# Final mix of the expert results: uneven chunks and a per-chunk split of tiles between engines

A Trainium2 kernel in raw Bass, reviewed for correctness before it was run.

## The reference

~~~python
import numpy as np
import jax
import jax.numpy as jnp
def _softmax(x, axis=-1):
    return jax.nn.softmax(x, axis=axis)
def _gelu(x):
    return jax.nn.gelu(x, approximate=True)
def _silu(x):
    return jax.nn.silu(x)
def _sigmoid(x):
    return jax.nn.sigmoid(x)
def _layernorm(x, axis=-1, eps=1e-05):
    m = jnp.mean(x, axis=axis, keepdims=True)
    v = jnp.var(x, axis=axis, keepdims=True)
    return (x - m) / jnp.sqrt(v + eps)
def _scatter_add(tgt, idx, src, axis=0):
    return tgt.at[idx].add(src)
def _segment_sum(src, seg, n):
    return jax.ops.segment_sum(src, seg, n)
kernel_name = 'mk_vit_tower_d1_tok_img512_r4_1a7c7f'
def setup_inputs(seed: int=0):
    np.random.seed(seed)
    _w = jnp.asarray
    def _rec_inputs():
        import jax
        import jax.numpy as jnp
        _rk = jax.random.key(seed)
        x = -0.000392918 + 0.999932 * jax.random.normal(jax.random.fold_in(_rk, 1), (32, 1, 128, 128), jnp.float32)
        return x
    x = _rec_inputs()
    def _L0_tok_setup():
        import math
        import jax, jax.numpy as jnp
        import numpy as np
        PW = PH = 16
        EMB = 128
        HID = 128
        B, H, W = (64, 128, 128)
        L = H // PW * (W // PH)
        SIGMA_ZERO = 0.1
        def _f_noise(x):
            return jnp.sign(x) * jnp.sqrt(jnp.abs(x))
        def _noisy_linear(x, w, b, sw, sb, eps_in, eps_out):
            ei = _f_noise(eps_in)
            eo = _f_noise(eps_out)
            w_n = w + sw * (eo[:, None] * ei[None, :])
            b_n = b + sb * eo
            return x @ w_n.T + b_n
        def _unfold_patches(x):
            b = x.shape[0]
            p = x.reshape(b, H // PW, PW, W // PH, PH)
            p = p.transpose(0, 1, 3, 2, 4)
            return p.reshape(b, L, PW * PH)
        def _pos_encoding(x):
            pos = jnp.arange(L, dtype=jnp.float32)[:, None]
            div = jnp.exp(jnp.arange(0, EMB, 2, dtype=jnp.float32) * (-math.log(10000.0) / EMB))
            ang = pos * div
            pe = jnp.stack([jnp.sin(ang), jnp.cos(ang)], axis=-1).reshape(L, EMB)
            return x + pe[None, :, :]
        key = jax.random.key(seed)
        ks = jax.random.split(key, 12)
        in_f = PW * PH
        sig = SIGMA_ZERO / math.sqrt(in_f)
        bnd1 = 1.0 / math.sqrt(in_f)
        bnd3 = 1.0 / math.sqrt(HID)
        u = lambda k, shape, bnd: jax.random.uniform(k, shape, jnp.float32, -bnd, bnd)
        return {'inputs': jax.random.normal(ks[0], (B, 1, H, W), jnp.float32), 'W1_w': u(ks[1], (HID, in_f), bnd1), 'W1_b': u(ks[2], (HID,), bnd1), 'W1_sw': jnp.full((HID, in_f), sig, jnp.float32), 'W1_sb': jnp.full((HID,), sig, jnp.float32), 'W2_w': u(ks[3], (HID, in_f), bnd1), 'W2_b': u(ks[4], (HID,), bnd1), 'W2_sw': jnp.full((HID, in_f), sig, jnp.float32), 'W2_sb': jnp.full((HID,), sig, jnp.float32), 'W3_w': u(ks[5], (EMB, HID), bnd3), 'W3_b': u(ks[6], (EMB,), bnd3), 'eps_in1': jax.random.normal(ks[7], (in_f,), jnp.float32), 'eps_out1': jax.random.normal(ks[8], (HID,), jnp.float32), 'eps_in2': jax.random.normal(ks[9], (in_f,), jnp.float32), 'eps_out2': jax.random.normal(ks[10], (HID,), jnp.float32)}
    _L0_tok_all = _L0_tok_setup()
    _L0_tok_in = {k: v for k, v in _L0_tok_all.items() if k in ('W1_w', 'W1_b', 'W1_sw', 'W1_sb', 'W2_w', 'W2_b', 'W2_sw', 'W2_sb', 'W3_w', 'W3_b', 'eps_in1', 'eps_out1', 'eps_in2', 'eps_out2')}
    del _L0_tok_all
    def _L0_attn_setup():
        import jax, jax.numpy as jnp
        import numpy as np
        INNER_DIM = 64
        HEAD_NUM = 8
        D_MODEL = 128
        key = jax.random.key(seed)
        k1, k2, k3 = jax.random.split(key, 3)
        x = jax.random.normal(k1, (4, 512, D_MODEL), dtype=jnp.float32)
        kernel = jax.random.uniform(k2, (3 * HEAD_NUM, D_MODEL, INNER_DIM), dtype=jnp.float32, minval=-0.05, maxval=0.05)
        head_kernel = jax.random.uniform(k3, (INNER_DIM * HEAD_NUM, D_MODEL), dtype=jnp.float32, minval=-0.05, maxval=0.05)
        return {'x': x, 'kernel': kernel, 'head_kernel': head_kernel}
    _L0_attn_all = _L0_attn_setup()
    _L0_attn_in = {k: v for k, v in _L0_attn_all.items() if k in ('kernel', 'head_kernel')}
    del _L0_attn_all
    def _L0_ffn_setup():
        import jax, jax.numpy as jnp
        import numpy as np
        D = 128
        E = 8
        K = 2
        EXP = 4
        LN_EPS = 1e-05
        key = jax.random.key(seed)
        ks = jax.random.split(key, 8)
        B, T = (8, 512)
        Dh = D * EXP
        x = jax.random.normal(ks[0], (B, T, D), dtype=jnp.float32)
        ln_g = jnp.ones((D,), dtype=jnp.float32)
        ln_b = jnp.zeros((D,), dtype=jnp.float32)
        lim_r = np.sqrt(6.0 / (D + E)).astype(np.float32)
        w_r = jax.random.uniform(ks[1], (E, D), dtype=jnp.float32, minval=-lim_r, maxval=lim_r)
        b_r = jnp.zeros((E,), dtype=jnp.float32)
        lim1 = np.sqrt(6.0 / (D + Dh)).astype(np.float32)
        W1 = jax.random.uniform(ks[2], (E, D, Dh), dtype=jnp.float32, minval=-lim1, maxval=lim1)
        b1 = jnp.zeros((E, Dh), dtype=jnp.float32)
        W2 = jax.random.uniform(ks[3], (E, Dh, D), dtype=jnp.float32, minval=-lim1, maxval=lim1)
        b2 = jnp.zeros((E, D), dtype=jnp.float32)
        return {'x': x, 'ln_g': ln_g, 'ln_b': ln_b, 'w_r': w_r, 'b_r': b_r, 'W1': W1, 'b1': b1, 'W2': W2, 'b2': b2}
    _L0_ffn_all = _L0_ffn_setup()
    _L0_ffn_in = {k: v for k, v in _L0_ffn_all.items() if k in ('ln_g', 'ln_b', 'w_r', 'b_r', 'W1', 'b1', 'W2', 'b2')}
    del _L0_ffn_all
    return {'x': x, 'L0_tok_W1_w': _L0_tok_in['W1_w'], 'L0_tok_W1_b': _L0_tok_in['W1_b'], 'L0_tok_W1_sw': _L0_tok_in['W1_sw'], 'L0_tok_W1_sb': _L0_tok_in['W1_sb'], 'L0_tok_W2_w': _L0_tok_in['W2_w'], 'L0_tok_W2_b': _L0_tok_in['W2_b'], 'L0_tok_W2_sw': _L0_tok_in['W2_sw'], 'L0_tok_W2_sb': _L0_tok_in['W2_sb'], 'L0_tok_W3_w': _L0_tok_in['W3_w'], 'L0_tok_W3_b': _L0_tok_in['W3_b'], 'L0_tok_eps_in1': _L0_tok_in['eps_in1'], 'L0_tok_eps_out1': _L0_tok_in['eps_out1'], 'L0_tok_eps_in2': _L0_tok_in['eps_in2'], 'L0_tok_eps_out2': _L0_tok_in['eps_out2'], 'L0_attn_kernel': _L0_attn_in['kernel'], 'L0_attn_head_kernel': _L0_attn_in['head_kernel'], 'L0_ffn_ln_g': _L0_ffn_in['ln_g'], 'L0_ffn_ln_b': _L0_ffn_in['ln_b'], 'L0_ffn_w_r': _L0_ffn_in['w_r'], 'L0_ffn_b_r': _L0_ffn_in['b_r'], 'L0_ffn_W1': _L0_ffn_in['W1'], 'L0_ffn_b1': _L0_ffn_in['b1'], 'L0_ffn_W2': _L0_ffn_in['W2'], 'L0_ffn_b2': _L0_ffn_in['b2']}
def reference(x, L0_tok_W1_w, L0_tok_W1_b, L0_tok_W1_sw, L0_tok_W1_sb, L0_tok_W2_w, L0_tok_W2_b, L0_tok_W2_sw, L0_tok_W2_sb, L0_tok_W3_w, L0_tok_W3_b, L0_tok_eps_in1, L0_tok_eps_out1, L0_tok_eps_in2, L0_tok_eps_out2, L0_attn_kernel, L0_attn_head_kernel, L0_ffn_ln_g, L0_ffn_ln_b, L0_ffn_w_r, L0_ffn_b_r, L0_ffn_W1, L0_ffn_b1, L0_ffn_W2, L0_ffn_b2):
    import jax
    import jax.numpy as jnp
    def _L0_tok_ref(inputs, W1_w, W1_b, W1_sw, W1_sb, W2_w, W2_b, W2_sw, W2_sb, W3_w, W3_b, eps_in1, eps_out1, eps_in2, eps_out2):
        import math
        import jax, jax.numpy as jnp
        import numpy as np
        PW = PH = 16
        EMB = 128
        HID = 128
        B, H, W = (64, 128, 128)
        L = H // PW * (W // PH)
        SIGMA_ZERO = 0.1
        def _f_noise(x):
            return jnp.sign(x) * jnp.sqrt(jnp.abs(x))
        def _noisy_linear(x, w, b, sw, sb, eps_in, eps_out):
            ei = _f_noise(eps_in)
            eo = _f_noise(eps_out)
            w_n = w + sw * (eo[:, None] * ei[None, :])
            b_n = b + sb * eo
            return x @ w_n.T + b_n
        def _unfold_patches(x):
            b = x.shape[0]
            p = x.reshape(b, H // PW, PW, W // PH, PH)
            p = p.transpose(0, 1, 3, 2, 4)
            return p.reshape(b, L, PW * PH)
        def _pos_encoding(x):
            pos = jnp.arange(L, dtype=jnp.float32)[:, None]
            div = jnp.exp(jnp.arange(0, EMB, 2, dtype=jnp.float32) * (-math.log(10000.0) / EMB))
            ang = pos * div
            pe = jnp.stack([jnp.sin(ang), jnp.cos(ang)], axis=-1).reshape(L, EMB)
            return x + pe[None, :, :]
        x = _unfold_patches(inputs)
        g = _noisy_linear(x, W1_w, W1_b, W1_sw, W1_sb, eps_in1, eps_out1)
        x_gate = g * jnp.tanh(jax.nn.softplus(g))
        x_inner = _noisy_linear(x, W2_w, W2_b, W2_sw, W2_sb, eps_in2, eps_out2)
        x = x_gate * x_inner
        x = x @ W3_w.T + W3_b
        return _pos_encoding(x)
    def _L0_attn_ref(x, kernel, head_kernel):
        import jax, jax.numpy as jnp
        import numpy as np
        INNER_DIM = 64
        HEAD_NUM = 8
        D_MODEL = 128
        H, K = (HEAD_NUM, INNER_DIM)
        w = kernel.reshape(H, 3, kernel.shape[1], K)
        wq, wk, wv = (w[:, 0], w[:, 1], w[:, 2])
        q = jnp.einsum('bsd,hdk->bhsk', x, wq)
        k = jnp.einsum('bsd,hdk->bhsk', x, wk)
        v = jnp.einsum('bsd,hdk->bhsk', x, wv)
        scores = jnp.einsum('bhsk,bhtk->bhst', q, k) / jnp.sqrt(jnp.asarray(K, x.dtype))
        probs = jax.nn.softmax(scores, axis=-1)
        o = jnp.einsum('bhst,bhtk->bhsk', probs, v)
        B, _, S, _ = o.shape
        concated = jnp.transpose(o, (0, 2, 1, 3)).reshape(B, S, H * K)
        return jnp.einsum('bse,ed->bsd', concated, head_kernel)
    def _L0_ffn_ref(x, ln_g, ln_b, w_r, b_r, W1, b1, W2, b2):
        import jax, jax.numpy as jnp
        import numpy as np
        D = 128
        E = 8
        K = 2
        EXP = 4
        LN_EPS = 1e-05
        B, T, d = x.shape
        mu = jnp.mean(x, axis=-1, keepdims=True)
        var = jnp.mean(jnp.square(x - mu), axis=-1, keepdims=True)
        h = (x - mu) * jax.lax.rsqrt(var + LN_EPS) * ln_g + ln_b
        logits = jnp.einsum('btd,ed->bte', h, w_r) + b_r
        topk_vals, topk_idx = jax.lax.top_k(logits, K)
        gates = jax.nn.softmax(topk_vals, axis=-1)
        hf = h.reshape(B * T, d)
        hid = jax.nn.gelu(jnp.einsum('nd,edf->nef', hf, W1) + b1, approximate=False)
        expert_stack = jnp.einsum('nef,efd->ned', hid, W2) + b2
        idx_flat = topk_idx.reshape(B * T, K)
        gates_flat = gates.reshape(B * T, K)
        gathered = jnp.take_along_axis(expert_stack, idx_flat[:, :, None], axis=1)
        mixed = jnp.sum(gathered * gates_flat[:, :, None], axis=1).reshape(B, T, d)
        return x + mixed
    h = _L0_tok_ref(x, L0_tok_W1_w, L0_tok_W1_b, L0_tok_W1_sw, L0_tok_W1_sb, L0_tok_W2_w, L0_tok_W2_b, L0_tok_W2_sw, L0_tok_W2_sb, L0_tok_W3_w, L0_tok_W3_b, L0_tok_eps_in1, L0_tok_eps_out1, L0_tok_eps_in2, L0_tok_eps_out2)
    h = h + _L0_attn_ref(_layernorm(h, axis=-1), L0_attn_kernel, L0_attn_head_kernel)
    h = h + _L0_ffn_ref(_layernorm(h, axis=-1), L0_ffn_ln_g, L0_ffn_ln_b, L0_ffn_w_r, L0_ffn_b_r, L0_ffn_W1, L0_ffn_b1, L0_ffn_W2, L0_ffn_b2)
    return h
_drawn_inputs = setup_inputs
def setup_inputs(seed=0):
    import zlib
    import numpy as np
    out = dict(_drawn_inputs(seed))
    spreads = {'L0_tok_W1_sw': (0.0062500000931322575, 0.6),
     'L0_tok_W1_sb': (0.0062500000931322575, 0.6),
     'L0_tok_W2_sw': (0.0062500000931322575, 0.6),
     'L0_tok_W2_sb': (0.0062500000931322575, 0.6),
     'L0_ffn_ln_g': (1.0, 0.2),
     'L0_ffn_ln_b': (0.0, 0.1),
     'L0_ffn_b_r': (0.0, 0.303),
     'L0_ffn_b1': (0.0, 0.1),
     'L0_ffn_b2': (0.0, 0.1)}
    factors = {'L0_tok_W1_b': 3.312, 'L0_tok_W2_b': 3.449}
    for name, (base, spread) in spreads.items():
        noise = np.random.default_rng([zlib.crc32(name.encode()), seed]).standard_normal(out[name].shape)
        drawn = base * np.exp(spread * noise) if base else spread * noise
        out[name] = jnp.asarray(drawn.astype(out[name].dtype))
    for name, factor in factors.items():
        out[name] = (out[name] * factor).astype(out[name].dtype)
    return out
~~~

## The kernel before

This version passed the check below.

Parts that the change does not touch are left out, as marked.

~~~python
from contextlib import ExitStack
import concourse.bass as bass
from concourse import mybir
F32 = mybir.dt.float32
BF16 = mybir.dt.bfloat16
I32 = mybir.dt.int32
U32 = mybir.dt.uint32
ALU = mybir.AluOpType
ACT = mybir.ActivationFunctionType
AX_X = mybir.AxisListType.X
P = 128
IMAGES, SIDE, PATCH = 32, 128, 16
L = (SIDE // PATCH) ** 2
D = 128
NTOK = IMAGES * L
HEADS, HD = 8, 64
PAIRS = HEADS // 2
EXPERTS, HID = 8, 512
FC = HID // P
GROUP = 256
GROUPS = NTOK // GROUP
TILES = GROUP // P
IPG = GROUP // L
IPT = P // L
BANK = 512
EPS = 1e-5
ROWLEN = D + 1
EXPERT_TILE = 256
TAIL = 2 * GROUP + EXPERT_TILE
REGION = NTOK + TAIL
IDLE_ROWS = EXPERTS * REGION
TAIL_ROWS = EXPERTS * TAIL
C_IDENT = 0
C_UPPER = C_IDENT + P
C_POS = C_UPPER + P
C_IOTA = C_POS + D
C_EBASE = C_IOTA + TILES * EXPERTS
C_DEST = C_EBASE + TILES * EXPERTS
C_STEP = C_DEST + 2 * TILES
C_BASE = C_STEP + EXPERTS
C_LOWER = C_BASE + EXPERTS
C_TAIL = C_LOWER + EXPERTS * EXPERTS
TAIL_R = TAIL // P
C_END = C_TAIL + EXPERTS * TAIL_R
T_W = 0
T_SW = T_W + 2 * 2 * P
T_EI = T_SW + 2 * 2 * P
T_VEC = T_EI + 4
T_W3 = T_VEC + 6
T_ROUTER = T_W3 + P
T_B1 = T_ROUTER + EXPERTS
T_END = T_B1 + EXPERTS * FC
R_EO = 0
R_B3 = R_EO + 2 * P
R_G = R_B3 + D
R_B = R_G + D
R_BR = R_B + D
R_B2 = R_BR + EXPERTS
R_END = R_B2 + EXPERTS * D
def constants():
# ... lines 61 to 71 left out
    c[:, C_IOTA:C_EBASE] = np.tile(np.arange(EXPERTS), TILES)
    c[:, C_EBASE:C_DEST] = np.tile(np.arange(EXPERTS) * REGION, TILES)
    for k in range(2):
        for i in range(TILES):
            c[:, C_DEST + k * TILES + i] = p + i * P + k * NTOK
    c[:, C_STEP:C_BASE] = np.arange(EXPERTS) * EXPERT_TILE
    c[:, C_BASE:C_LOWER] = np.arange(EXPERTS) * REGION - IDLE_ROWS
    c[:, C_LOWER:C_TAIL] = (np.arange(EXPERTS)[None, :] <= np.arange(EXPERTS)[:, None]).reshape(-1)
    for e in range(EXPERTS):
        for r in range(TAIL_R):
            c[:, C_TAIL + TAIL_R * e + r] = 2 * NTOK + e * TAIL + TAIL_R * p + r
    return c
def vit_tower(nc, patches, small, rows, attn, E_W1, E_W2, consts, out):
    rows_dram = nc.dram_tensor("expert_rows", [IDLE_ROWS + EXPERTS * EXPERT_TILE, ROWLEN], F32, kind="Internal").ap()
    mixed_dram = nc.dram_tensor("chosen_rows", [2 * NTOK + TAIL_ROWS, D], F32, kind="Internal").ap()
    ctx = ExitStack()
    with ctx:
        def sb(name, shape, dt=F32):
            return ctx.enter_context(nc.sbuf_tensor(name, shape, dt))
        def sem(name):
            return ctx.enter_context(nc.semaphore(name))
# ... lines 93 to 123 left out
        tail = sb("tail", [P, EXPERTS, TAIL_R, ROWLEN])
        xT = sb("xT", [P, 2, NTOK])
        gpre = sb("gpre", [P, GROUP])
        gclip = sb("gclip", [P, GROUP])
# ... lines 128 to 174 left out
        topf = sb("topf", [P, TILES, 2])
        diff = sb("diff", [P, NTOK // P])
        ediff = sb("ediff", [P, NTOK // P])
        eone = sb("eone", [P, NTOK // P])
        onehot = sb("onehot", [P, 2, TILES, EXPERTS])
        picks = sb("picks", [P, TILES, EXPERTS], BF16)
# ... lines 181 to 184 left out
        slot = sb("slot", [P, 2 * TILES], U32)
        gates = sb("gates", [P, 2, NTOK // P])
        cnt = sb("cnt", [P, 2, EXPERTS])
        over = sb("over", [P, EXPERTS, EXPERTS])
# ... lines 189 to 191 left out
        ends = sb("ends", [P, EXPERTS])
        first_rows_f = sb("first_rows_f", [P, EXPERTS])
        first_rows = sb("first_rows", [P, EXPERTS], I32)
        work_f = sb("work_f", [P, 3, EXPERTS])
        work = sb("work", [P, 3, EXPERTS], I32)
        fill = sb("fill", [P, EXPERTS], I32)
        ring = sb("ring", [P, 2, 2, ROWLEN])
        xe = [sb(f"xe{h}", [P, ROWLEN]) for h in range(2)]
        xeT = sb("xeT", [P, EXPERT_TILE])
        hid = sb("hid", [P, FC, EXPERT_TILE])
        idx_next = sb("idx_next", [P, 2], U32)
        idx_now = [sb(f"idx_now{h}", [P, 1], U32) for h in range(2)]
        ye = [sb(f"ye{h}", [P, D]) for h in range(2)]
        first = sb("first", [P, NTOK // P, D])
        second = sb("second", [P, NTOK // P, D])
        ps = ctx.enter_context(nc.psum_tensor("ps", [P, 8, BANK], F32))
        S_BANK, V_BANK, PT_BANK, O_BANK, Z_BANK, N_BANK = 0, 2, 3, 4, 5, 7
        VALUES_BANKS = (V_BANK, O_BANK)
        ROUTER_BANK, ROWS_BANK = PT_BANK, S_BANK + 1
        HID_BANKS, XET_BANK, Y_BANKS = (0, 1, 5, 6), N_BANK, (3, 4)
        names = """cst_in vec_in small_in w3_in eo_in rows_in attn_in x_in0 x_in1 x_in2 ew_in noise_a noise_step w_noise
            bias_ready posb bf_ready run0 tail_ready qkT_p qkTs
            embed_p gpre_ready up_ready clip_ready exp_ready num_ready den_ready log_ready rec_ready fac_step
            gu_ready gnu_ready mT_ready w3_p ln1_step ln1_ln ln1_guess xn_ready xnT_p xnT_ready
            z_p z_out s_p v_p vs_ready soft_max soft_sub soft_sum soft_rec e_ready prob_ready pt_p probT_ready pv_p
            o_ready wo_p h1_ready hh_ready hy_ready ln2_step ln2_ln ln2_guess send_step send_ready hft_p hfT_ready
            lg_p route_step gate_exp gate_step rank_p slot_ready scattered
            full_step rest_p rest_step rows_ready work_ready tail_out idle_out fill_p fill_step xe_in ring_free xe_ready xet_p xeT_ready hid_p
            hid_ready y_p ye_ready idx_step idx_ready0 idx_ready1 y_out0 y_out1 fin_in0 fin_in1 fin_in2 fin_in3 scaled mix_step mix_step_p out_done passed""".split()
        s = {n: sem(n) for n in names}
        def wait(eng, name, g, per=1, k=0):
            if isinstance(g, int) and g < 0:
                return
            eng.wait_ge(s[name], g * per + k + 1)
        LN1, LN2, ROUTE = 9, 11, 16
        def entry(eng, e, what, lo, hi):
            return eng.value_load(work[0:1, what, e:e + 1], min_val=lo, max_val=hi)
        def end_of(eng, e):
            if e == 0:
                eng.wait_ge(s["work_ready"], 1)
            return entry(eng, e, 0, EXPERTS, 6 * EXPERTS)
        def expert_steps(eng, step, between):
            ends = []
            def load(e):
                if e < EXPERTS:
                    ends.append(end_of(eng, e))
            for e in range(EXPERTS):
                step(e, e, (lambda: load(0)) if e == EXPERTS - 1 else (lambda: None))
                between(e)
            start = EXPERTS
            for e in range(EXPERTS):
                end = ends[e]
                with eng.Fori(start, end) as j:
                    step(e, j, lambda: load(e + 1))
                start = end
        def apart(eng):
            eng.sem_inc(s["passed"])
        def g_is(g, n):
            return isinstance(g, int) and g == n
        def g_is_last(g):
            return g_is(g, GROUPS - 1)
        FIRST_STEP, LOOP_FROM, LOOP_TO, LAST_STEP = -3, 2, GROUPS - 3, GROUPS - 1
        def rows_at(g):
            return V_BANK if g_is_last(g) else ROWS_BANK
        def router_at(g, col, width):
            bank, base = (V_BANK, GROUP) if g_is_last(g) else (ROUTER_BANK, 0)
            return ps[:, bank, base + col:base + col + width]
        def has(g):
            return not isinstance(g, int) or 0 <= g < GROUPS
        def all_steps(eng, step):
            for g in range(FIRST_STEP, LOOP_FROM):
                step(g)
            with eng.Fori(LOOP_FROM, LOOP_TO) as g:
                step(g)
            for g in range(LOOP_TO, LAST_STEP + 1):
                step(g)
        def h_at(g):
            return h_all[:, g, :, :] if isinstance(g, int) else \
                h_all[:].rearrange("p g i d -> p (g i) d")[:, bass.ds(g * TILES, TILES), :]
        def h_tile(g, i):
            return h_all[:, g, i, :] if isinstance(g, int) else \
                h_all[:].rearrange("p g i d -> p (g i d)")[:, bass.ds(g * (TILES * D) + i * D, D)]
        MIX, MIX_DVE = 4, 3
        def h_and_norm(t):
            return h_all[:, t // TILES, t % TILES, :]
        def ring_at(j):
            return ring[:].rearrange("p j h c -> p (j h) c")[:, bass.ds((j % 2) * 2, 2), :]
        def z_src(q):
            return ps[:, Z_BANK + (q + 1) % 2, :].rearrange("p (h b t) -> p h b t", h=2, b=IPG)
        def z_dst(q):
            return zs[:, :, 2 * q:2 * q + 2, :].rearrange("p b h t -> p h b t")
        block = ctx.enter_context(nc.Block())
        @block.sync
        def _(sp):
            def load_patches(n, a, b):
                sp.dma_start(xT[:, :, a:b], patches[:, :, a:b]).then_inc(s[f"x_in{n}"], 16)
            sp.dma_start(sm[:, T_EI:T_W3], small[:, T_EI:T_W3]).then_inc(s["vec_in"], 16)
            sp.dma_start(sm[:, T_W:T_EI], small[:, T_W:T_EI]).then_inc(s["small_in"], 16)
            load_patches(0, 0, GROUP)
            sp.dma_start(cst[:], consts).then_inc(s["cst_in"], 16)
            load_patches(1, GROUP, 4 * GROUP)
            sp.dma_start(sm[:, T_W3:T_END], small[:, T_W3:T_END]).then_inc(s["w3_in"], 16)
            sp.dma_start(at[:].rearrange("p a b c -> p (a b c)"), attn).then_inc(s["attn_in"], 16)
            sp.dma_start(row[:, R_B3:R_END], rows[R_B3:R_END].partition_broadcast(P)).then_inc(s["rows_in"], 16)
            load_patches(2, 4 * GROUP, NTOK)
            sp.wait_ge(s["x_in2"], 16)
            sp.dma_start(ew1[:].rearrange("p e f -> p (e f)"), E_W1).then_inc(s["ew_in"], 16)
            sp.dma_start(ew2[:].rearrange("p e c d -> p (e c d)"), E_W2).then_inc(s["ew_in"], 16)
            sp.wait_ge(s["tail_ready"], 2)
            sp.dma_start(rows_dram[IDLE_ROWS:IDLE_ROWS + EXPERT_TILE, :].rearrange("(p r) c -> p r c", p=P),
                         tail[:, 0, 0:EXPERT_TILE // P, :]).then_inc(s["idle_out"], 16)
            sp.wait_ge(s["fill_step"], 2)
            for e in range(EXPERTS):
                n = sp.value_load(fill[0:1, e:e + 1], min_val=0, max_val=NTOK)
                dst = rows_dram[bass.ds(n + e * REGION, TAIL), :]
                sp.dma_start(dst.rearrange("(p r) c -> p r c", r=TAIL_R), tail[:, e, :, :])\
# ... lines 308 to 319 left out
            apart(sp)
            firsts = [sp.value_load(first_rows[0:1, e:e + 1], min_val=0, max_val=IDLE_ROWS) for e in range(2)]
            for e in range(EXPERTS):
                def load_next(e=e):
                    if e + 2 < EXPERTS:
                        firsts.append(sp.value_load(first_rows[0:1, e + 2:e + 3], min_val=0, max_val=IDLE_ROWS))
                load_step(e, firsts[e], load_next)
            def entries(e):
                return entry(sp, e, 2, 0, IDLE_ROWS), entry(sp, e, 1, 1, EXPERTS), \
                    entry(sp, e, 0, EXPERTS, 6 * EXPERTS)
            sp.wait_ge(s["work_ready"], 1)
            total, (first_row, c, end) = EXPERTS, entries(0)
            sp.wait_ge(s["scattered"], 16 * GROUPS * 2 * TILES)
            for e in range(EXPERTS):
                after = []
                def load_entries(e=e, after=after):
                    if e + 1 < EXPERTS:
                        after.extend(entries(e + 1))
                with sp.Fori(0, c) as i:
                    load_step(i + total, i * EXPERT_TILE + first_row, load_entries)
                total = end
                if after:
                    first_row, c, end = after
            load_step(total, 0, lambda: None)
            load_step(total + 1, 0, lambda: None)
            for h in range(2):
                sp.wait_ge(s[f"y_out{h}"], (total + 1) * 16)
            mv_ = mixed_dram[0:2 * NTOK, :].rearrange("(k t p) d -> k p t d", k=2, p=P)
            for q in range(NTOK // P // MIX):
                cols = slice(MIX * q, MIX * q + MIX)
                sp.dma_start(first[:, cols, :], mv_[0][:, cols, :]).then_inc(s[f"fin_in{q}"], 16)
                sp.dma_start(second[:, cols, :], mv_[1][:, cols, :]).then_inc(s[f"fin_in{q}"], 16)
            ov = out.rearrange("a l d -> (a l) d").rearrange("(t p) d -> p t d", p=P)
            for q in range(NTOK // P // MIX):
                cols = slice(MIX * q, MIX * q + MIX)
                sp.wait_ge(s["mix_step"], 2 * MIX_DVE * (q + 1))
                sp.wait_ge(s["mix_step_p"], 2 * (q + 1))
                sp.dma_start(ov[:, cols, :], first[:, cols, :]).then_inc(s["out_done"], 16)
            sp.wait_ge(s["out_done"], 16 * (NTOK // P // MIX))
        @block.gpsimd
        def _(pool):
            pool.memset(ones[:], 1.0).then_inc(s["bf_ready"], 1)
            pool.memset(run[:], 0.0).then_inc(s["run0"], 1)
            pool.memset(tail[:], 0.0).then_inc(s["tail_ready"], 1)
            pool.wait_ge(s["cst_in"], 16)
            pool.wait_ge(s["tail_ready"], 1)
            pool.tensor_copy(tail[:, :, :, D], cst[:, C_TAIL:C_END].rearrange("p (e r) -> p e r", e=EXPERTS))\
                .then_inc(s["tail_ready"], 1)
            pool.tensor_copy(dest[:].rearrange("p k i -> p (k i)"), cst[:, C_DEST:C_STEP])\
                .then_inc(s["send_step"], 1)
            pool.wait_ge(s["tail_ready"], 2)
            for h in range(2):
                pool.dma_start(mixed_dram[2 * NTOK + h * P:2 * NTOK + (h + 1) * P, :], tail[:, 0, 0, 0:D])\
                    .then_inc(s[f"y_out{h}"], 16)
            def probabilities(g, i):
                wait(pool, "e_ready", g, TILES, i)
                wait(pool, "soft_rec", g, TILES, i)
                wait(pool, "pt_p", g - 1, TILES, i)
                pool.tensor_tensor(prob[:, i, :, :], sx[:, i, :, :],
                                   srec[:, i, :].unsqueeze(2).broadcast_to([P, HEADS, L]), ALU.mult)\
                    .then_inc(s["prob_ready"], 1)
            def rows_to_send(g):
                if g_is(g, 0):
                    pool.wait_ge(s["rows_in"], 16)
                wait(pool, "hh_ready", g, TILES, 1)
                pool.tensor_tensor(hg[:], hh[:], g_row.unsqueeze(1).broadcast_to([P, TILES, D]), ALU.mult)\
                    .then_inc(s["send_step"], 1)
# ... lines 387 to 428 left out
                    probabilities(g, 1)
                if has(g - 1):
                    rows_to_send(g - 1)
                if has(g + 3):
                    times_numerator(g + 3)
                if has(g - 1):
                    scatter(g - 1)
            all_steps(pool, step)
            scatter_tile(2 * TILES - 1)
            def results(e, j, load_end):
                for h in range(2):
                    pool.wait_ge(s["ye_ready"], j * 2 + h + 3)
                    apart(pool)
                    pool.indirect_dma_start(
                        mixed_dram, bass.IndirectOffsetOnAxis(ap=idx_now[h][:, 0:1], axis=0),
                        ye[h][:], None).then_inc(s[f"y_out{h}"], 16)
                load_end()
            def last_rows(n):
                if n == 1:
                    rows_to_send(GROUPS - 1)
                if n == 3:
                    wait(pool, "slot_ready", GROUPS - 1)
                    wait(pool, "send_ready", GROUPS - 1, 2, 1)
                if n in (3, 4):
                    for tile in range(TILES):
                        scatter_tile((n - 3) * TILES + tile)
            expert_steps(pool, results, last_rows)
            pool.wait_ge(s["hy_ready"], GROUPS * TILES)
            for q in range(NTOK // P // MIX):
                t = MIX * q + MIX_DVE
                pool.wait_ge(s["scaled"], 2 * q + 2)
                pool.tensor_tensor(first[:, t, :], first[:, t, :], h_and_norm(t), ALU.add)\
                    .then_inc(s["mix_step_p"], 1)
                pool.wait_ge(s["mix_step_p"], 2 * q + 1)
                pool.tensor_tensor(first[:, t, :], first[:, t, :], second[:, t, :], ALU.add)\
                    .then_inc(s["mix_step_p"], 1)
        @block.scalar
        def _(act):
            act.dma_start(row[:, R_EO:R_B3], rows[R_EO:R_B3].partition_broadcast(P)).then_inc(s["eo_in"], 16)
            act.preload_act_table(ACT.Sqrt)
            act.wait_ge(s["vec_in"], 16)
            ei_in = sm[:, T_EI:T_VEC]
            ec_in = sm[:, T_VEC + 4:T_VEC + 6]
            act.activation(ei_abs[:], ei_in, ACT.Abs).then_inc(s["noise_a"], 1)
            act.activation(ei_sgn[:], ei_in, ACT.Sign).then_inc(s["noise_a"], 1)
            act.activation(ec_abs[:], ec_in, ACT.Abs).then_inc(s["noise_a"], 1)
            act.activation(ec_sgn[:], ec_in, ACT.Sign).then_inc(s["noise_a"], 1)
            act.wait_ge(s["noise_a"], 4)
            act.activation(ei_abs[:], ei_abs[:], ACT.Sqrt).then_inc(s["noise_a"], 1)
            act.activation(ec_abs[:], ec_abs[:], ACT.Sqrt).then_inc(s["noise_a"], 1)
            act.wait_ge(s["eo_in"], 16)
            eo_in = row[:, R_EO:R_B3].rearrange("p (n h) -> p n h", n=2)
            act.activation(eo_abs[:], eo_in, ACT.Abs).then_inc(s["noise_a"], 1)
            act.activation(eo_sgn[:], eo_in, ACT.Sign).then_inc(s["noise_a"], 1)
            act.wait_ge(s["noise_a"], 8)
            act.activation(eo_abs[:], eo_abs[:], ACT.Sqrt).then_inc(s["noise_a"], 1)
            act.preload_act_table_set("natural_log_exp_and_others")
            def qk_products_out():
                act.wait_ge(s["qkT_p"], 1)
                for par in range(2):
                    act.activation(qkT[:, par::2, :], ps[:, 2 + par, :].rearrange("p (a d) -> p a d", d=D), ACT.Copy,
                                   scale=HD ** -0.5).then_inc(s["qkTs"], 1)
            def linears_out(g):
                wait(act, "embed_p", g)
# ... lines 493 to 500 left out
            def gate_guess(g):
                wait(act, "den_ready", g)
                act.activation(glog[:], gden[:], ACT.Ln).then_inc(s["log_ready"], 1)
                wait(act, "log_ready", g)
                act.activation(grec[:], glog[:], ACT.Exp, scale=-1.0).then_inc(s["rec_ready"], 1)
            def norm1(g):
                wait(act, "ln1_step", g, LN1, 5)
                act.activation(ln1[:], ve1[:], ACT.Ln).then_inc(s["ln1_ln"], 1)
                wait(act, "ln1_ln", g)
                act.activation(r1[:], ln1[:], ACT.Exp, scale=-0.5).then_inc(s["ln1_guess"], 1)
            def norm1_out(g):
                wait(act, "xnT_p", g)
                wait(act, "v_p", g - 1, TILES, 1)
                act.activation(xnT[:], ps[:, N_BANK, GROUP:2 * GROUP], ACT.Copy).then_inc(s["xnT_ready"], 1)
            def z_out(g, q):
                wait(act, "z_p", g, 4, q)
                act.activation(z_dst(q), z_src(q), ACT.Copy).then_inc(s["z_out"], 1)
            def values(g, i):
                wait(act, "v_p", g, TILES, i)
                wait(act, "pv_p", g - 1, TILES, i)
                act.activation(vs[:, i].rearrange("p b a k -> p (b a k)"), ps[:, VALUES_BANKS[i], :], ACT.Copy)\
                    .then_inc(s["vs_ready"], 1)
            def expo(g, i):
# ... lines 524 to 526 left out
            def probs_out(g, i):
                wait(act, "pt_p", g, TILES, i)
                wait(act, "pv_p", g - 1, TILES, i)
                act.activation(probT[:, i].rearrange("p a b -> p (a b)"), ps[:, PT_BANK, :], ACT.Copy)\
                    .then_inc(s["probT_ready"], 1)
            def o_out(g, i):
                wait(act, "pv_p", g, TILES, i)
                wait(act, "wo_p", g - 1)
                act.activation(oT[:, i].rearrange("p a b -> p (a b)"), ps[:, O_BANK, :], ACT.Copy)\
                    .then_inc(s["o_ready"], 1)
            def norm2(g):
                wait(act, "ln2_step", g, LN2, 5)
                act.activation(ln2[:], ve2[:], ACT.Ln).then_inc(s["ln2_ln"], 1)
                wait(act, "ln2_ln", g)
                act.activation(r2[:], ln2[:], ACT.Exp, scale=-0.5).then_inc(s["ln2_guess"], 1)
            def norm2_out(g):
                wait(act, "ln2_step", g, LN2, 10)
                wait(act, "send_step", g - 1, 4, 1)
                apart(act)
                for i in range(TILES):
                    act.activation(hh[:, i, :], h_tile(g, i), ACT.Identity, scale=rstd2[:, 1, i:i + 1],
                                   bias=shift2[:, 1, i:i + 1]).then_inc(s["hh_ready"], 1)
            def add_norm2(g):
                wait(act, "hh_ready", g, TILES, 1)
                apart(act)
                for i in range(TILES):
                    act.activation(h_tile(g, i), h_tile(g, i), ACT.Identity, scale=grow2[:, i:i + 1],
                                   bias=shift2[:, 0, i:i + 1]).then_inc(s["hy_ready"], 1)
            def send_copy(g):
                wait(act, "send_ready", g, 2, 0)
                act.activation(send[1][:, :, 0:D], send[0][:, :, 0:D], ACT.Copy).then_inc(s["send_ready"], 1)
            def hfT_out(g):
                wait(act, "hft_p", g)
                act.activation(hfT[:].rearrange("p i t -> p (i t)"), ps[:, rows_at(g), 0:GROUP], ACT.Copy)\
                    .then_inc(s["hfT_ready"], 1)
            def step(g):
# ... lines 563 to 602 left out
                if has(g):
                    o_out(g, 1)
            act.wait_ge(s["bias_ready"], 1)
            all_steps(act, step)
            act.preload_act_table(ACT.Gelu)
            act.wait_ge(s["w3_in"], 16)
            def hidden(e, j, load_end):
                for f in range(FC):
                    act.wait_ge(s["hid_p"], j * FC + f + 1)
                    act.activation(hid[:, f, :], ps[:, HID_BANKS[f], 0:EXPERT_TILE], ACT.Gelu,
                                   bias=sm[:, T_B1 + e * FC + f:T_B1 + e * FC + f + 1])\
                        .then_inc(s["hid_ready"], 1)
                load_end()
            def last_rows(n):
                if n == 0:
                    act.preload_act_table_set("natural_log_exp_and_others")
                    norm2(GROUPS - 1)
                    act.preload_act_table(ACT.Gelu)
                if n == 1:
                    norm2_out(GROUPS - 1)
                    add_norm2(GROUPS - 1)
                if n == 2:
                    send_copy(GROUPS - 1)
                    hfT_out(GROUPS - 1)
            expert_steps(act, hidden, last_rows)
            wait(act, "route_step", GROUPS - 1, ROUTE, 3)
            act.activation(ediff[:], diff[:], ACT.Exp).then_inc(s["gate_exp"], 1)
            act.wait_ge(s["gate_step"], 3)
            for q in range(NTOK // P // MIX):
                t = MIX * q + MIX_DVE
                act.wait_ge(s[f"fin_in{q}"], 32)
                for k, chosen in enumerate((first, second)):
                    act.activation(chosen[:, t, :], chosen[:, t, :], ACT.Copy, scale=gates[:, k, t:t + 1])\
                        .then_inc(s["scaled"], 1)
        @block.vector
        def _(dve):
            dve.wait_ge(s["noise_a"], 6)
            dve.tensor_tensor(ei[:], ei_abs[:], ei_sgn[:], ALU.mult).then_inc(s["noise_step"], 1)
            dve.tensor_tensor(ec[:], ec_abs[:], ec_sgn[:], ALU.mult).then_inc(s["noise_step"], 1)
            dve.wait_ge(s["noise_step"], 2)
            dve.tensor_tensor(bias_t[:], sm[:, T_VEC + 2:T_VEC + 4], ec[:], ALU.mult).then_inc(s["noise_step"], 1)
            dve.wait_ge(s["noise_step"], 3)
            dve.tensor_tensor(bias_tok[:], bias_t[:], sm[:, T_VEC:T_VEC + 2], ALU.add).then_inc(s["bias_ready"], 1)
            dve.wait_ge(s["noise_a"], 9)
            dve.tensor_tensor(eo[:], eo_abs[:], eo_sgn[:], ALU.mult).then_inc(s["noise_step"], 1)
            dve.wait_ge(s["noise_step"], 4)
            dve.wait_ge(s["small_in"], 16)
            for n in range(2):
                for k in range(2):
                    dve.scalar_tensor_tensor(noise[:, n, k, :], eo[:, n, :], ei[:, 2 * n + k:2 * n + k + 1],
                                             sw_tokT[:, n, k, :], ALU.mult, ALU.mult).then_inc(s["noise_step"], 1)
            dve.wait_ge(s["noise_step"], 8)
            dve.tensor_tensor(w_tokT, w_tokT, noise[:], ALU.add).then_inc(s["w_noise"], 1)
            dve.wait_ge(s["cst_in"], 16)
            dve.tensor_copy(upper[:], cst[:, C_UPPER:C_UPPER + P]).then_inc(s["bf_ready"], 1)
            dve.wait_ge(s["run0"], 1)
            def newton(name, g, per, k, ve, r, n, to):
                dve.scalar_tensor_tensor(n, r, -0.5, r, ALU.mult, ALU.mult).then_inc(s[name], 1)
                wait(dve, name, g, per, k)
                dve.tensor_tensor(n, n, ve, ALU.mult).then_inc(s[name], 1)
                wait(dve, name, g, per, k + 1)
                dve.scalar_tensor_tensor(to, n, 1.5, r, ALU.add, ALU.mult).then_inc(s[name], 1)
# ... lines 665 to 796 left out
            def diff_at(g):
                return diff[:, g * TILES:(g + 1) * TILES] if isinstance(g, int) else \
                    diff[:, bass.ds(g * TILES, TILES)]
            def step(g):
# ... lines 801 to 820 left out
                if g_is_last(g):
                    return
                if has(g - 1):
                    route_a(g - 1)
# ... lines 825 to 834 left out
            def by_expert(v):
                return v.unsqueeze(1).broadcast_to([P, EXPERTS, EXPERTS])
            def full_steps():
                def done(k):
# ... lines 839 to 875 left out
            dve.nop().then_inc(s["ring_free"], 2)
            dve.nop().then_inc(s["ye_ready"], 2)
            def fetch(j):
                dve.wait_ge(s["xe_in"], (j + 1) * 16)
# ... lines 880 to 885 left out
            def next_places(j):
                dve.wait_ge(s["xe_ready"], j + 1)
                dve.tensor_copy(idx_next[:, 0:1], xe[0][:, D:D + 1]).then_inc(s["idx_step"], 1)
                dve.wait_ge(s["ring_free"], j + 3)
                dve.tensor_copy(idx_next[:, 1:2], xe[1][:, D:D + 1]).then_inc(s["idx_step"], 1)
                dve.wait_ge(s["idx_step"], j * 2 + 2)
            all_steps(dve, step)
            full_steps()
# ... lines 894 to 901 left out
            def results(e, j, load_end):
# ... lines 903 to 905 left out
                for h in range(2):
                    dve.wait_ge(s[f"y_out{h}"], j * 16 + 16)
                    dve.tensor_copy(idx_now[h][:], idx_next[:, h:h + 1]).then_inc(s[f"idx_ready{h}"], 1)
                    dve.wait_ge(s["y_p"], j * 2 + h + 1)
                    dve.tensor_tensor(ye[h][:], ps[:, Y_BANKS[h], 0:D], b2_row[:, e, :], ALU.add)\
                        .then_inc(s["ye_ready"], 1)
                for h in range(2):
                    dve.wait_ge(s[f"idx_ready{h}"], j + 1)
                next_places(j + 1)
                fetch(j + 2)
            def last_rows(n):
                if n == 0:
                    norm2_b(GROUPS - 1)
                if n == 2:
                    route_a(GROUPS - 1)
                if n == 3:
                    route_b(GROUPS - 1)
                if n == 4:
                    rest_steps()
            expert_steps(dve, results, last_rows)
            dve.wait_ge(s["hy_ready"], GROUPS * TILES)
            dve.wait_ge(s["gate_exp"], 1)
            dve.tensor_scalar(eone[:], ediff[:], 1.0, None, ALU.add).then_inc(s["gate_step"], 1)
            dve.wait_ge(s["gate_step"], 1)
            dve.reciprocal(gates[:, 0], eone[:]).then_inc(s["gate_step"], 1)
            dve.wait_ge(s["gate_step"], 2)
            dve.tensor_tensor(gates[:, 1], gates[:, 0], ediff[:], ALU.mult).then_inc(s["gate_step"], 1)
            dve.wait_ge(s["gate_step"], 3)
            for q in range(NTOK // P // MIX):
                tiles = range(MIX * q, MIX * q + MIX_DVE)
                dve.wait_ge(s[f"fin_in{q}"], 32)
                for t in tiles:
                    dve.scalar_tensor_tensor(first[:, t, :], first[:, t, :], gates[:, 0, t:t + 1], h_and_norm(t),
                                             ALU.mult, ALU.add).then_inc(s["mix_step"], 1)
                for n, t in enumerate(tiles):
                    dve.wait_ge(s["mix_step"], 2 * MIX_DVE * q + n + 1)
                    dve.scalar_tensor_tensor(first[:, t, :], second[:, t, :], gates[:, 1, t:t + 1],
                                             first[:, t, :], ALU.mult, ALU.add).then_inc(s["mix_step"], 1)
        @block.tensor
        def _(pe):
            def qk_products():
                pe.wait_ge(s["attn_in"], 16)
                for h in range(HEADS):
                    a, par = h // 2, h % 2
                    r = slice(par * HD, par * HD + HD)
                    last = pe.matmul(ps[:, 2 + par, a * D:(a + 1) * D], wkT[r, a, :], wqT[r, a, :],
                                     start=True, stop=True)
                last.then_inc(s["qkT_p"], 1)
            def embed(g):
                if isinstance(g, int) and g <= 1:
                    pe.wait_ge(s[f"x_in{g}"], 16)
                    pe.wait_ge(s["w_noise"], 1)
                if isinstance(g, int) and g == 4:
                    pe.wait_ge(s["x_in2"], 16)
                if isinstance(g, int) and g <= 2:
                    wait(pe, "up_ready", g - 1)
                else:
                    wait(pe, "z_out", g - 3, 4, 3)
                for n in range(2):
                    for k in range(2):
                        last = pe.matmul(ps[:, Z_BANK, n * GROUP:(n + 1) * GROUP], w_tokT[:, n, k, :], xT_at(g, k),
                                         start=(k == 0), stop=(k == 1))
                last.then_inc(s["embed_p"], 1)
            def xT_at(g, k):
                return xT[:, k, g * GROUP:(g + 1) * GROUP] if isinstance(g, int) else \
                    xT[:].rearrange("p k t -> p (k t)")[:, bass.ds(g * GROUP + k * NTOK, GROUP)]
            def project(g):
                if g_is(g, 0):
# ... lines 974 to 1036 left out
            def attend(g, i):
# ... lines 1038 to 1042 left out
                for a in range(PAIRS):
                    for b in range(IPT):
                        for par in range(2):
                            r = slice(par * HD, par * HD + HD)
                            last = pe.matmul(ps[r, O_BANK, a * P + b * L:a * P + (b + 1) * L], vs[r, i, b, a, :],
                                             probT[r, i, a, b * L:(b + 1) * L], start=True, stop=True)
# ... lines 1049 to 1085 left out
            def step(g):
# ... lines 1087 to 1118 left out
                if g_is_last(g):
                    return
                if has(g):
                    out_project(g)
# ... lines 1123 to 1136 left out
            def expert(e, j, load_end):
# ... lines 1138 to 1144 left out
                for f in range(FC):
                    pe.wait_ge(s["hid_ready"], j * FC + f + 1)
                    if f == 0:
                        pe.wait_ge(s["ye_ready"], j * 2 + 2)
                    if f == 0 and g_is(j, 0):
                        wait(pe, "route_step", GROUPS - 2, ROUTE, 13)
                    for h in range(2):
                        last = pe.matmul(ps[:, Y_BANKS[h], 0:D], hid[:, f, h * P:(h + 1) * P], ew2[:, e, f, :],
                                         start=(f == 0), stop=(f == FC - 1))
                        if f == FC - 1:
                            last.then_inc(s["y_p"], 1)
            def last_rows(n):
                if n == 2:
# ... lines 1158 to 1164 left out
def _laid_out(i):
    import numpy as np
    def t(name):
        return np.asarray(i[name])
    def cols(v, n):
        return v.reshape(n, P).T
    tok, ffn = "L0_tok_", "L0_ffn_"
    patches = t("x").reshape(IMAGES, SIDE // PATCH, PATCH, SIDE // PATCH, PATCH).transpose(2, 4, 0, 1, 3)
    patches = patches.reshape(2, P, NTOK).transpose(1, 0, 2)
    def linear(w):
        return t(tok + w).T.reshape(2, P, P).transpose(1, 0, 2).reshape(P, 2 * P)
    small = np.concatenate(
        [linear("W1_w"), linear("W2_w"), linear("W1_sw"), linear("W2_sw"),
         cols(t(tok + "eps_in1"), 2), cols(t(tok + "eps_in2"), 2)]
        + [cols(t(tok + n), 1) for n in ("W1_b", "W2_b", "W1_sb", "W2_sb", "eps_out1", "eps_out2")]
        + [t(tok + "W3_w").T, t(ffn + "w_r").T, cols(t(ffn + "b1").reshape(-1), EXPERTS * FC)], axis=1)
    rows = np.concatenate([t(tok + "eps_out1"), t(tok + "eps_out2"), t(tok + "W3_b"), t(ffn + "ln_g"),
                           t(ffn + "ln_b"), t(ffn + "b_r"), t(ffn + "b2").reshape(-1)])
# ... lines 1183 to 1188 left out
    w2 = t(ffn + "W2").reshape(EXPERTS, FC, P, D).transpose(2, 0, 1, 3).reshape(P, EXPERTS * FC * D)
    return {"patches": patches, "small": small, "rows": rows, "attn": attn, "w1": w1, "w2": w2,
            "constants": constants()}
def kernel(**inputs):
# ... lines 1193 to 1198 left out
    for name, a in _laid_out(inputs).items():
        a = _np.ascontiguousarray(a)
        arrays[f"in_{name}_dram"] = a
        args.append(nc.dram_tensor(f"in_{name}_dram", a.shape, _mybir.dt.from_np(a.dtype), kind="ExternalInput").ap())
    args.append(nc.dram_tensor("out_0_dram", (IMAGES, L, D), F32, kind="ExternalOutput").ap())
    vit_tower(nc, *args)
    r = _run(nc, [arrays], core_ids=[0])
    return r.results[0]["out_0_dram"]
~~~

## The change

The last stage loads the two chosen expert rows of every token, weights them by the gates, adds the normalised residual and stores the result. Instead of four equal chunks with three tiles on Vector and one on Scalar plus GpSimd, a table `MIX_SPLIT` now gives five chunks of 4, 4, 4, 3 and 1 tiles, each with its own split. All slices and the semaphore targets that count tiles come from prefix sums over that table. The aim is to balance the engines better and to leave only a small chunk to compute and store at the end.

~~~diff
--- before.py
+++ after.py
@@ -216,9 +216,9 @@
             z_p z_out s_p v_p vs_ready soft_max soft_sub soft_sum soft_rec e_ready prob_ready pt_p probT_ready pv_p
             o_ready wo_p h1_ready hh_ready hy_ready ln2_step ln2_ln ln2_guess send_step send_ready hft_p hfT_ready
             lg_p route_step gate_exp gate_step rank_p slot_ready scattered
             full_step rest_p rest_step rows_ready work_ready tail_out idle_out fill_p fill_step xe_in ring_free xe_ready xet_p xeT_ready hid_p
-            hid_ready y_p ye_ready idx_step idx_ready0 idx_ready1 y_out0 y_out1 fin_in0 fin_in1 fin_in2 fin_in3 scaled mix_step mix_step_p out_done passed""".split()
+            hid_ready y_p ye_ready idx_step idx_ready0 idx_ready1 y_out0 y_out1 fin_in0 fin_in1 fin_in2 fin_in3 fin_in4 scaled mix_step mix_step_p out_done passed""".split()
         s = {n: sem(n) for n in names}
         def wait(eng, name, g, per=1, k=0):
             if isinstance(g, int) and g < 0:
                 return
@@ -270,9 +270,20 @@
                 h_all[:].rearrange("p g i d -> p (g i) d")[:, bass.ds(g * TILES, TILES), :]
         def h_tile(g, i):
             return h_all[:, g, i, :] if isinstance(g, int) else \
                 h_all[:].rearrange("p g i d -> p (g i d)")[:, bass.ds(g * (TILES * D) + i * D, D)]
-        MIX, MIX_DVE = 4, 3
+        MIX_SPLIT = ((3, 1), (2, 2), (3, 1), (2, 1), (1, 0))
+        CHUNKS = len(MIX_SPLIT)
+        chunk_from = [sum(sum(c) for c in MIX_SPLIT[:q]) for q in range(CHUNKS + 1)]
+        assert chunk_from[-1] == NTOK // P
+        def chunk(q):
+            return slice(chunk_from[q], chunk_from[q + 1])
+        def vector_tiles(q):
+            return range(chunk_from[q], chunk_from[q] + MIX_SPLIT[q][0])
+        def other_tiles(q):
+            return range(chunk_from[q] + MIX_SPLIT[q][0], chunk_from[q + 1])
+        def mixed_before(q, part):
+            return sum(c[part] for c in MIX_SPLIT[:q])
         def h_and_norm(t):
             return h_all[:, t // TILES, t % TILES, :]
         def ring_at(j):
             return ring[:].rearrange("p j h c -> p (j h) c")[:, bass.ds((j % 2) * 2, 2), :]
@@ -344,19 +355,19 @@
             load_step(total + 1, 0, lambda: None)
             for h in range(2):
                 sp.wait_ge(s[f"y_out{h}"], (total + 1) * 16)
             mv_ = mixed_dram[0:2 * NTOK, :].rearrange("(k t p) d -> k p t d", k=2, p=P)
-            for q in range(NTOK // P // MIX):
-                cols = slice(MIX * q, MIX * q + MIX)
+            for q in range(CHUNKS):
+                cols = chunk(q)
                 sp.dma_start(first[:, cols, :], mv_[0][:, cols, :]).then_inc(s[f"fin_in{q}"], 16)
                 sp.dma_start(second[:, cols, :], mv_[1][:, cols, :]).then_inc(s[f"fin_in{q}"], 16)
             ov = out.rearrange("a l d -> (a l) d").rearrange("(t p) d -> p t d", p=P)
-            for q in range(NTOK // P // MIX):
-                cols = slice(MIX * q, MIX * q + MIX)
-                sp.wait_ge(s["mix_step"], 2 * MIX_DVE * (q + 1))
-                sp.wait_ge(s["mix_step_p"], 2 * (q + 1))
+            for q in range(CHUNKS):
+                cols = chunk(q)
+                sp.wait_ge(s["mix_step"], 2 * mixed_before(q + 1, 0))
+                sp.wait_ge(s["mix_step_p"], 2 * mixed_before(q + 1, 1))
                 sp.dma_start(ov[:, cols, :], first[:, cols, :]).then_inc(s["out_done"], 16)
-            sp.wait_ge(s["out_done"], 16 * (NTOK // P // MIX))
+            sp.wait_ge(s["out_done"], 16 * CHUNKS)
         @block.gpsimd
         def _(pool):
             pool.memset(ones[:], 1.0).then_inc(s["bf_ready"], 1)
             pool.memset(run[:], 0.0).then_inc(s["run0"], 1)
@@ -453,16 +464,16 @@
                     for tile in range(TILES):
                         scatter_tile((n - 3) * TILES + tile)
             expert_steps(pool, results, last_rows)
             pool.wait_ge(s["hy_ready"], GROUPS * TILES)
-            for q in range(NTOK // P // MIX):
-                t = MIX * q + MIX_DVE
-                pool.wait_ge(s["scaled"], 2 * q + 2)
-                pool.tensor_tensor(first[:, t, :], first[:, t, :], h_and_norm(t), ALU.add)\
-                    .then_inc(s["mix_step_p"], 1)
-                pool.wait_ge(s["mix_step_p"], 2 * q + 1)
-                pool.tensor_tensor(first[:, t, :], first[:, t, :], second[:, t, :], ALU.add)\
-                    .then_inc(s["mix_step_p"], 1)
+            for q in range(CHUNKS):
+                for n, t in enumerate(other_tiles(q), mixed_before(q, 1)):
+                    pool.wait_ge(s["scaled"], 2 * n + 2)
+                    pool.tensor_tensor(first[:, t, :], first[:, t, :], h_and_norm(t), ALU.add)\
+                        .then_inc(s["mix_step_p"], 1)
+                    pool.wait_ge(s["mix_step_p"], 2 * n + 1)
+                    pool.tensor_tensor(first[:, t, :], first[:, t, :], second[:, t, :], ALU.add)\
+                        .then_inc(s["mix_step_p"], 1)
         @block.scalar
         def _(act):
             act.dma_start(row[:, R_EO:R_B3], rows[R_EO:R_B3].partition_broadcast(P)).then_inc(s["eo_in"], 16)
             act.preload_act_table(ACT.Sqrt)
@@ -627,14 +638,14 @@
             expert_steps(act, hidden, last_rows)
             wait(act, "route_step", GROUPS - 1, ROUTE, 3)
             act.activation(ediff[:], diff[:], ACT.Exp).then_inc(s["gate_exp"], 1)
             act.wait_ge(s["gate_step"], 3)
-            for q in range(NTOK // P // MIX):
-                t = MIX * q + MIX_DVE
-                act.wait_ge(s[f"fin_in{q}"], 32)
-                for k, chosen in enumerate((first, second)):
-                    act.activation(chosen[:, t, :], chosen[:, t, :], ACT.Copy, scale=gates[:, k, t:t + 1])\
-                        .then_inc(s["scaled"], 1)
+            for q in range(CHUNKS):
+                for t in other_tiles(q):
+                    act.wait_ge(s[f"fin_in{q}"], 32)
+                    for k, chosen in enumerate((first, second)):
+                        act.activation(chosen[:, t, :], chosen[:, t, :], ACT.Copy, scale=gates[:, k, t:t + 1])\
+                            .then_inc(s["scaled"], 1)
         @block.vector
         def _(dve):
             dve.wait_ge(s["noise_a"], 6)
             dve.tensor_tensor(ei[:], ei_abs[:], ei_sgn[:], ALU.mult).then_inc(s["noise_step"], 1)
@@ -930,16 +941,16 @@
             dve.reciprocal(gates[:, 0], eone[:]).then_inc(s["gate_step"], 1)
             dve.wait_ge(s["gate_step"], 2)
             dve.tensor_tensor(gates[:, 1], gates[:, 0], ediff[:], ALU.mult).then_inc(s["gate_step"], 1)
             dve.wait_ge(s["gate_step"], 3)
-            for q in range(NTOK // P // MIX):
-                tiles = range(MIX * q, MIX * q + MIX_DVE)
+            for q in range(CHUNKS):
+                tiles = vector_tiles(q)
                 dve.wait_ge(s[f"fin_in{q}"], 32)
                 for t in tiles:
                     dve.scalar_tensor_tensor(first[:, t, :], first[:, t, :], gates[:, 0, t:t + 1], h_and_norm(t),
                                              ALU.mult, ALU.add).then_inc(s["mix_step"], 1)
                 for n, t in enumerate(tiles):
-                    dve.wait_ge(s["mix_step"], 2 * MIX_DVE * q + n + 1)
+                    dve.wait_ge(s["mix_step"], 2 * mixed_before(q, 0) + n + 1)
                     dve.scalar_tensor_tensor(first[:, t, :], second[:, t, :], gates[:, 1, t:t + 1],
                                              first[:, t, :], ALU.mult, ALU.add).then_inc(s["mix_step"], 1)
         @block.tensor
         def _(pe):
~~~

## The check

The check is the build for the chip, then a run in the instruction-level simulator with its race detector on. The run must end, and the outputs must be finite and agree with the reference within bounds. The ways it can end:

A. it passes
B. a data race: two accesses to the same memory (SBUF, PSUM or DRAM) that nothing orders, a PSUM bank conflict among them
C. a semaphore race: a wait that different increments can meet, or an increment or clear that is not ordered with a wait and can change what the wait sees
D. deadlock or hang: instructions wait on each other for ever, whether the build finds the cycle, the simulator stops, or the run times out
E. NaN or inf turns up in an output or on the way
F. wrong values: finite, but they differ from the reference by more than the check allows
G. a read of memory that was never written or still holds another tile's data, or an access out of bounds
H. the build refuses the kernel: no space, an operand or instruction that the hardware rules do not allow, or a check of the builder such as low-precision accumulation
I. the chip stops the program with an error

## The review, before the run

The change touches only the tail after the expert loop: the loads of `first` and `second`, the weighting, the two adds and the stores.

**Partition of the tiles.**
- `NTOK // P` is 16. The chunk sizes are 4, 4, 4, 3, 1, so `chunk_from` is [0, 4, 8, 12, 15, 16], and the assert holds.
- `vector_tiles` gives 0-2, 4-5, 8-10, 12-13, 15. `other_tiles` gives 3, 6-7, 11, 14 and nothing for the last chunk. Each tile appears exactly once.
- `mixed_before(q, 0)` for q = 0..5 is 0, 3, 5, 8, 10, 11. `mixed_before(q, 1)` is 0, 1, 3, 4, 5, 5.

**Loads.**
- Each chunk has its own `fin_in{q}`, and `fin_in4` is in the names list. Two DMAs add 16 each, and the readers wait for 32. This is the full count, which by the Trainium skill's DMA page is the only value that means all data has landed.
- All ten loads are issued before SP's first store wait, so SP cannot block a load that another engine needs.
- The `y_out` waits before them are unchanged, so the reads of `mixed_dram` stay ordered after the scatters.
- A one-tile slice `15:16` keeps three dims on both sides, [128, 1, 128].

**Vector (`mix_step`).**
- Each chunk does one pass of v increments, then a second pass of v.
- Second-pass waits are `2 * mixed_before(q, 0) + n + 1`: 1-3, 7-8, 11-13, 17-18, 21. The counter before each chunk is 0, 6, 10, 16, 20, so each wait names exactly the first-pass write of the same tile. The total is 22.
- This engine is the only incrementer, in program order. The same-engine read after write is still covered by a semaphore, including the one-tile chunk with nothing between its two operations.

**Scalar to GpSimd (`scaled`).**
- Scalar walks tiles 3, 6, 7, 11, 14 and adds two per tile, after `fin_in{q}` reaches 32. The repeated wait in chunk 1 is harmless.
- GpSimd walks the same list with `enumerate(other_tiles(q), mixed_before(q, 1))`, so n is 0, 1, 2, 3, 4 across chunks. Its waits `2 * n + 2` are 2, 4, 6, 8, 10, each meaning both scaled copies of that tile are written.
- Had n restarted in each chunk or followed q, chunk 1's second tile would read early. The start value prevents that.

**GpSimd (`mix_step_p`).** Waits `2 * n + 1` are 1, 3, 5, 7, 9, each after the first add of its own tile. The total is 10.

**Stores.**
- SP waits `mix_step` for 6, 10, 16, 20, 22 and `mix_step_p` for 2, 6, 8, 10, 10. These are the exact cumulative totals through each chunk, and every one is reached.
- Chunk 4 has no GpSimd tile. Its wait of 10 is already met, and tile 15 is covered by 22.
- `out_done` gets 5 × 16 and is waited for at `16 * CHUNKS` = 80.

**Other accesses.**
- `h_all` is read after `hy_ready` reaches `GROUPS * TILES` on both Vector and GpSimd, as before.
- `gates` is read after `gate_step` 3 on both Scalar and Vector.
- Vector works on 512-byte tile columns disjoint from those of Scalar and GpSimd. Stores of one chunk do not overlap the computing of another.
- There are no PSUM operands in this stage, so GpSimd's lack of PSUM access does not matter.

**Build.** The visible names come to 107 semaphores against the skill overview's 256. No SBUF is added. No visible use of `MIX` or `MIX_DVE` survives. Dtypes and instruction forms are unchanged.

**Numerics.** Tiles 6 and 14 move from Vector to Scalar plus GpSimd, and tile 15 moves the other way. Both paths compute fp32 h + g0·a + g1·b, differing by rounding only.

**Least trusted place.** This is the two-tile chunk, where Scalar, GpSimd and SP must agree on a running tile index. The numbers above agree. What remains is a use of the removed names in lines not shown.

A 95%, B 1%, C 1%, D 1%, E 0.3%, F 0.7%, G 0.3%, H 0.5%, I 0.2%.

Forecast: A

## The result

The version passed the check.

## Why

The change replaces the constants `MIX` and `MIX_DVE` by `MIX_SPLIT`, so every wait target in the final stage that counts tiles had to become a prefix sum or follow a running tile index. The pass agrees with a count of all of them.

**Which engine owns which tile.** `chunk_from` is [0, 4, 8, 12, 15, 16]. Vector takes 0-2, 4-5, 8-10, 12-13 and 15, while Scalar and GpSimd take 3, 6, 7, 11 and 14. The two sets are disjoint and cover all 16 tiles, so the two arithmetic paths never touch the same columns of `first` or `second`.

**Loads.** Both DMAs of a chunk add 16 to its own `fin_in{q}`, and readers wait for 32. No other DMA shares that semaphore, so 32 can only mean that both transfers have landed. `fin_in4` is in the list of names; without it, `s["fin_in4"]` would be a missing key during the build. All loads are issued before SP's first wait for a store, so no engine waits for a load queued behind a store.

**Scalar to GpSimd.** Scalar adds two to `scaled` per tile, for tiles 3, 6, 7, 11, 14. GpSimd runs `enumerate(other_tiles(q), mixed_before(q, 1))`, so n is 0 to 4 and its waits are 2, 4, 6, 8, 10. This is the place where a slip would be easiest:
- Without the start value, n would be 0 and 1 in chunk 1. Tile 6 would then wait for 2, which tile 3 alone had reached, and GpSimd could read columns that Scalar had yet to scale.
- With the old `2 * q + 2`, tiles 6 and 7 would both wait for 4, and tile 7 would be unordered.

**The two passes on Vector.** The waits `2 * mixed_before(q, 0) + n + 1` are 1-3, 7-8, 11-13, 17-18 and 21. The counter stands at 0, 6, 10, 16 and 20 before the chunks, so each wait covers the first-pass write of the same tile. In the last chunk this wait is all that separates two dependent Vector instructions.

**Stores.** SP waits for `mix_step` at 6, 10, 16, 20, 22 and for `mix_step_p` at 2, 6, 8, 10, 10, which are the totals through each chunk.
- Had `2 * MIX_DVE * (q + 1)` stayed with the value 3, the wait for chunk 3 would be 24. Vector gives 22 in all, so SP would never pass it.
- Had `2 * (q + 1)` stayed for GpSimd, chunk 1 would wait for 4 where 6 is needed, and nothing would order tile 7's adds before its store.

These broken forms, like the two under Scalar to GpSimd, are worked out from the code; they were not run. The end wait `16 * CHUNKS` is 80 and matches five stores.

**Values.** Tiles 6 and 14 moved to Scalar and GpSimd, and tile 15 moved to Vector. Both paths compute the same sum in fp32, so only rounding can differ.

The run shows that the build, the race detector and the comparison accept this version. It does not show whether the new split is faster, nor how close the result lies to the bound.

## On a chip

No chip run is shown, so speed and behaviour on silicon stay open. The SBUF page of the Trainium skill says that a Vector instruction with two SBUF inputs and a GpSimd instruction that reads SBUF block each other on their shared ports; the mix can run such pairs side by side, so the balance the split aims at may come out differently, while the waits in the code do not depend on timing.

## The review in hindsight

The forecast was right. The deciding step was to write out every counter: `mixed_before` for both parts, then the increments and waits of `mix_step`, `scaled` and `mix_step_p` chunk by chunk, compared with the tile each wait protects.

The review also named the place it trusted least, the two-tile chunk, and closed it with the start value in `enumerate(other_tiles(q), mixed_before(q, 1))` rather than by noting that a wait exists.

One doubt it left open, a remaining use of `MIX` or `MIX_DVE` in the lines left out, is closed, for every line that the build executes, by the build having succeeded. No real flaw shows in its counts.

## What to carry to other kernels

When equal chunks become uneven ones, every target of the form constant × (q + 1) that counts tiles on a semaphore shared by all chunks must become a prefix sum or follow a running tile index, and with a running tile index producer and consumer must walk the tiles in the same order. Write out the counter before and after each chunk for each semaphore, and check the largest and smallest chunks, including one where an engine has no work. Check the totals too: a target above the total never comes, and a final target below it leaves the last increments unordered. A DMA semaphore means landed data only at its full count, so give each chunk's loads their own.
